# A change to a kernel

A Trainium2 kernel in raw Bass. Each change is traced through the code before it is run; then its result is given, and at the end why.

## The inputs

From the reference program:

~~~python
kernel_name = 'mk_xattn_ffn_d1_seqx_r4_acd5a2'
~~~

The reference program's inputs, by name, type and shape:

~~~text
x: float32 [16, 256, 256]
ctx_1024: float32 [16, 256, 256]
L0_xattn_Wq: float32 [256, 256]
L0_xattn_Wk: float32 [256, 256]
L0_xattn_Wv: float32 [256, 256]
L0_xattn_Wo: float32 [256, 256]
L0_ffn_gate_w: float32 [2, 256]
L0_ffn_w1: float32 [2, 256, 1024]
L0_ffn_b1: float32 [2, 1024]
L0_ffn_w2: float32 [2, 1024, 256]
L0_ffn_b2: float32 [2, 256]
L0_ffn_sw1: float32 [256, 1024]
L0_ffn_sb1: float32 [1024]
L0_ffn_sw2: float32 [1024, 256]
L0_ffn_sb2: float32 [256]
~~~

## The kernel

This version passes the check below. Parts that the changes do not touch are left out, as marked.

~~~python
from contextlib import ExitStack
import concourse.bass as bass
from concourse import mybir
ALU = mybir.AluOpType
ACT = mybir.ActivationFunctionType
AX_X = mybir.AxisListType.X
F32 = mybir.dt.float32
F32R = mybir.dt.float32r
BF16 = mybir.dt.bfloat16
P = 128
BATCH, SEQ, D = 16, 256, 256
HEADS, HD = 16, 16
PAIRS = HEADS // 2
BLOCK = 64
NBLK = SEQ // BLOCK
HIDDEN = 1024
EXPERTS = 3
DC = D // P
TT = SEQ // P
HT = HIDDEN // P
UNITS = EXPERTS * HT // 2
EPS = 1e-5
QSCALE = HD ** -0.5
SHIFT_ROW = 96
SROWS = 16
SCORE_STEPS = ((0,), (1, 2, 3), (4, 5, 6), (7, 8), (9, 10), (11, 12, 13), (14, 15))
PAIR_UP = {0: 6, 3: 7, 6: 8}
PAIR_DOWN = {1: 5, 4: 6, 7: 7}
S_JOBS = [("s", j) for j in range(PAIRS * TT)]
ST_JOBS = [("st", j) for j in range(HEADS)]
NEXT_JOBS = [("xT", 0), ("k", 0), ("q", 0), ("v", 0)]
CYCLE = (S_JOBS + [("mT", 0)] + NEXT_JOBS[:3] + ST_JOBS
         + [("at", 0), ("wo", 0), ("x2T", 0), NEXT_JOBS[3], ("mk", 0)])
WORK_BANKS = 3
BANK = {job: n % WORK_BANKS for n, job in enumerate(CYCLE)}
BANK["mk", 0] = WORK_BANKS - 1
EVACUATED = {
    "s": ("max_done", PAIRS * TT), "mT": ("m_lo", 1),
    "xT": ("xT_lo", 1), "k": ("k_lo", 1), "q": ("q_lo", 1), "v": ("v_copied", 1),
    "st": ("exp_done", HEADS), "at": ("at_lo", 1), "wo": ("x1_done", 1),
    "x2T": ("x2_lo", 1), "mk": ("mask_copied", 1),
}
PROJ_ORDER = (1, 0, 2, 3)
W1_PIECES = EXPERTS * DC * HIDDEN // 512
W2_PIECES = EXPERTS * HT // 2
EARLY_PIECES = 4
STAGES, LATE_STAGES = 7, 3
SLOTS = [n % STAGES for n in range(2 * STAGES)]
SLOTS += [n % LATE_STAGES for n in range(W1_PIECES + W2_PIECES - len(SLOTS))]
SEMS = (
# ... lines 51 to 61 left out
def R(ap):
    return ap.bitcast(F32R)
def flat(ap):
    return ap.rearrange("p a b -> p (a b)")
def xattn_ffn(nc, x, ctxT, wT, w1, w2, b1, b2, gate_w, ident, indicator, blocksum, headsum, out):
    with ExitStack() as ctx:
        def sb(name, shape, dt=F32):
            return ctx.enter_context(nc.sbuf_tensor(name, shape, dt))
        def ps(name, shape):
            return ctx.enter_context(nc.psum_tensor(name, shape, F32))
        sem = {name: ctx.enter_context(nc.semaphore(name)) for name in SEMS}
# ... lines 73 to 80 left out
        xin, x1, x1b = (sb(n, [P, TT, D]) for n in ("xin", "x1", "x1b"))
        xhat = sb("xhat", [P, TT, D])
        ctx_in = sb("ctx_in", [P, DC, SEQ])
        c_hi, c_lo = sb("c_hi_t", [P, DC, SEQ]), sb("c_lo_t", [P, DC, SEQ])
        a_hi, a_lo = sb("a_hi_t", [P, DC, SEQ]), sb("a_lo_t", [P, DC, SEQ])
        T = sb("T", [P, PAIRS, SEQ])
        qn = T[:, 0:4, :].rearrange("p (part c) t -> p part c t", part=2)
        kn = T[:, 4:8, :].rearrange("p (part c) t -> p part c t", part=2)
        QP, KP = sb("QP", [P, PAIRS, SEQ]), sb("KP", [P, PAIRS, 2, SEQ])
        V = sb("V", [P, TT, HEADS, 32])
        PT = sb("PT", [P, 4, TT, SEQ])
        nmax = sb("nmax", [P, TT, HEADS * NBLK])
        mT = sb("mT", [P, 2, P])
        X2 = sb("X2", [P, EXPERTS, 2, DC, SEQ])
        maskT = sb("maskT", [P, SEQ])
# ... lines 96 to 101 left out
        work = ps("work", [P, WORK_BANKS, 512])
        nd = ps("nd", [P, 2, 2, SEQ])
        hid, acc = ps("hid", [P, 2, 2, SEQ]), ps("acc", [P, TT, D])
        scratch_q = nc.dram_tensor("scratch_q", [2, D, SEQ], F32, kind="Internal").ap()
        scratch_k = nc.dram_tensor("scratch_k", [2, D, SEQ], F32, kind="Internal").ap()
        scratch_m = nc.dram_tensor("scratch_m", [2, HEADS * NBLK, SEQ], F32, kind="Internal").ap()
        def w1_piece(w, n):
            e, c, half = n // 4, n // 2 % 2, n % 2
            return w[:, e, c, 512 * half:512 * half + 512]
        def w2_piece(w, n):
            return w[:, 2 * n:2 * n + 2, :]
        pieces = [(w1_piece(w1, n), w1_piece(w1_hi, n), w1_piece(w1_lo, n)) for n in range(W1_PIECES)]
        pieces += [(w2_piece(w2, n), w2_piece(w2_hi, n), w2_piece(w2_lo, n)) for n in range(W2_PIECES)]
        def stage(n, like):
            s = (h32[:, 0], h32[:, 1], x1b[:, :, :], *(PT[:, k] for k in range(4)))[SLOTS[n]]
            s = flat(s)
            return s.rearrange("p (a b) -> p a b", a=2) if len(like.shape) == 3 else s
        def loaded(n):
            return sem[f"stage_loaded{SLOTS[n]}"], 16 * SLOTS[:n + 1].count(SLOTS[n])
        def by_vector(n):
            return n % 2 == 1 and n < 2 * STAGES
        def low_done(n):
            return (sem["stage_lo_dve" if by_vector(n) else "stage_lo_pool"],
                    sum(by_vector(m) == by_vector(n) for m in range(n + 1)))
        def unit_pieces(u):
            n = EARLY_PIECES + 2 * (u - 1)
            return range(n, min(n + 2, len(pieces))) if u else ()
        shared, first, second = (X2[:, e].rearrange("p h c t -> p (h c) t") for e in range(EXPERTS))
        def second_input(engine, queue, i):
            queue.wait_ge(sem["x2_lo"], i + 1)
            queue.wait_ge(sem["mask_copied"], i + 1)
            engine.tensor_tensor(R(second), shared, maskT[:, None, :].to_broadcast([P, 2 * DC, SEQ]),
                                 ALU.mult).then_inc(sem["x2_step"], 1)
        def first_input(engine, queue, i):
            queue.wait_ge(sem["x2_step"], i + 1)
            engine.tensor_tensor(R(first), shared, second, ALU.subtract).then_inc(sem["x2_masked"], 1)
        block = ctx.enter_context(nc.Block())
        @block.sync
        def _(sp):
            def load_x(n, first=False):
                if not first:
                    sp.wait_ge(sem["ln1_done"], n)
                sp.dma_start(xin[:, :, :], x[n].rearrange("(t p) d -> p t d", p=P)).then_inc(sem["x_loaded"], 16)
            def load_residual(n, first=False):
                if not first:
                    sp.wait_ge(sem["x1b_done"], n)
                sp.dma_start(x1[:, :, :], x[n].rearrange("(t p) d -> p t d", p=P)).then_inc(sem["res_loaded"], 16)
            def load_ctx(n, first=False):
                if not first:
                    sp.wait_ge(sem["c_lo"], n)
                sp.dma_start(ctx_in[:, :, :], ctxT[n].rearrange("(c p) t -> p c t", p=P)) \
                    .then_inc(sem["ctx_loaded"], 16)
            def bounce(n, part_done, parts, scratch, done):
                sp.wait_ge(sem[part_done], n + 1)
                sp.dma_start(scratch.rearrange("h (c p) t -> p h c t", p=P), parts).then_inc(sem[done], 16)
            def spread(bounced, q_bounced, k_bounced):
                sp.wait_ge(sem[k_bounced], bounced)
                for slot, part in enumerate((0, 0, 1)):
                    src = scratch_k[part].rearrange("(p s d) t -> s d p t", s=2, d=HD)
                    for s in range(2):
                        r = 48 * s + 16 * slot
                        sp.dma_start(KP[r:r + HD, :, s, :], src[s]).then_inc(sem["k_spread"], 16)
                sp.wait_ge(sem[q_bounced], bounced)
                for slot, part in enumerate((0, 1, 0)):
                    src = scratch_q[part].rearrange("(p s d) t -> s d p t", s=2, d=HD)
                    for s in range(2):
                        r = 48 * s + 16 * slot
                        sp.dma_start(QP[r:r + HD, :, :], src[s]).then_inc(sem["q_spread"], 16)
            def bounces(n):
                bounce(n, "k_lo", kn, scratch_k, "k_bounced")
                bounce(n, "q_lo", qn, scratch_q, "q_bounced")
            def shift(n):
                sp.wait_ge(sem["m_lo"], n + 1)
                rows = HEADS * NBLK
                for t in range(TT):
                    sp.dma_start(scratch_m[:, :, P * t:P * t + P].rearrange("h r q -> r h q"),
                                 mT[rows * t:rows * t + rows, :, :]).then_inc(sem["m_bounced"], 16)
                sp.wait_ge(sem["m_bounced"], 32 * n + 32)
                for part in range(2):
                    r = SHIFT_ROW + 8 * part
                    sp.dma_start(QP[r:r + 8, :, :], scratch_m[part].rearrange("(p r) t -> r p t", r=8)) \
                        .then_inc(sem["shift_spread"], 16)
            def store(n):
                sp.wait_ge(sem["y_done"], n + 1)
                sp.dma_start(out[n].rearrange("(t p) d -> p t d", p=P), x1b[:, :, :]).then_inc(sem["out_done"], 16)
            def iteration(i, ffn, more, loads=True):
                shift(i)
                if more:
# ... lines 190 to 192 left out
                if more:
                    assert HEADS == 16
                    sp.wait_ge(sem["st_full"], 16 * (i + 1))
                    spread(16 * (i + 1), "q_bounced", "k_bounced")
                if more and loads:
# ... lines 198 to 201 left out
            def load_projection(n):
                w = PROJ_ORDER[n]
                sp.dma_start(PT[:, w], wT[w]).then_inc(sem[f"proj_loaded{n}"], 16)
            load_x(0, first=True)
            load_projection(0)
            load_ctx(0, first=True)
            sp.dma_start(id32[:, :], ident).then_inc(sem["ident_loaded"], 16)
            load_projection(1)
            load_projection(2)
            load_projection(3)
            sp.dma_start(x1[SHIFT_ROW:SHIFT_ROW + SROWS, :, :], indicator).then_inc(sem["indicator_loaded"], 16)
            for dst, src in ((bias1[:, :], b1), (bsum[:, :], blocksum), (hsum[:, :, :], headsum),
                             (gate[:, :, :], bass.AP(tensor=gate_w.tensor, offset=0, ap=[[0, P], [D, 2], [1, D]])),
                             (maskT[:, :], bass.AP(tensor=b2.tensor, offset=0, ap=[[0, P], [1, D]])),
                             (flat(mT), bass.AP(tensor=b2.tensor, offset=D, ap=[[0, P], [1, D]])),
                             (bias2[:, :], bass.AP(tensor=b2.tensor, offset=2 * D, ap=[[0, P], [1, D]]))):
                sp.dma_start(dst, src).then_inc(sem["consts_loaded"], 16)
            bounce(0, "k_lo", kn, scratch_k, "first_k_bounced")
            bounce(0, "q_lo", qn, scratch_q, "first_q_bounced")
            sp.wait_ge(sem["zeroed"], 6)
            spread(16, "first_q_bounced", "first_k_bounced")
            sp.wait_ge(sem["consts_made"], 1)
            load_residual(0, first=True)
            load_ctx(1)
            load_x(1)
            iteration(0, False, True)
            with sp.Fori(1, BATCH - 2) as i:
                iteration(i, True, True)
            iteration(BATCH - 2, True, True, loads=False)
            iteration(BATCH - 1, True, False)
            store(BATCH - 1)
            sp.wait_ge(sem["out_done"], 16 * BATCH)
        @block.tensor
        def _(pe):
            def claim(i, job, more=True):
                same = [j for j in CYCLE if BANK[j] == BANK[job] and (more or j not in NEXT_JOBS)]
                at = same.index(job)
                before, iteration = (same[at - 1], i) if at else (same[-1], i - 1)
                name, count = EVACUATED[before[0]]
                n = iteration + 1 if before in NEXT_JOBS else iteration
                value = n * count + before[1] + 1
                if type(value) is not int or value > 0:
                    pe.wait_ge(sem[name], value)
                return work[:, BANK[job], :]
            def split_product(dst, stat, mov):
                steps = [(s, m) for c in range(len(stat)) for s, m in
                         ((stat[c][0], mov[c][0]), (stat[c][0], mov[c][1]), (stat[c][1], mov[c][0]))]
                for n, (s, m) in enumerate(steps):
                    mm = nc.tensor.matmul(dst, R(s), R(m), start=n == 0, stop=n == len(steps) - 1)
                return mm
            def front_xT(n, bank=None):
                bank = claim(n - 1, ("xT", 0)) if bank is None else bank
                pe.wait_ge(sem["ln1_done"], n + 1)
                for c in range(DC):
                    for t in range(TT):
                        mm = nc.tensor.transpose(bank[:, SEQ * c + P * t:SEQ * c + P * t + P],
                                                 xhat[:, t, P * c:P * c + P], id32[:, :])
                mm.then_inc(sem["xT_full"], 1)
            def front_project(n, name, w, src_hi, src_lo, ready, bank=None):
                bank = claim(n - 1, (name, 0)) if bank is None else bank
                pe.wait_ge(sem[ready], n + 1)
                for o in range(DC):
                    cols = slice(P * o, P * o + P)
                    mm = split_product(bank[:, SEQ * o:SEQ * o + SEQ],
                                       [(wp_hi[:, w, c, cols], wp_lo[:, w, c, cols]) for c in range(DC)],
                                       [(src_hi[:, c, :], src_lo[:, c, :]) for c in range(DC)])
                mm.then_inc(sem[f"{name}_full"], 1)
            def front_v(n, bank=None):
                bank = claim(n - 1, ("v", 0)) if bank is None else bank
                for t in range(TT):
                    rows = slice(P * t, P * t + P)
                    mm = split_product(bank[:, D * t:D * t + D],
                                       [(c_hi[:, c, rows], c_lo[:, c, rows]) for c in range(DC)],
                                       [(wp_hi[:, 2, c, :], wp_lo[:, 2, c, :]) for c in range(DC)])
                mm.then_inc(sem["v_full"], 1)
            def scores(i, j):
                bank = claim(i, ("s", j))
                if j == 0:
                    pe.wait_ge(sem["q_spread"], 96 * i + 96)
                    pe.wait_ge(sem["k_spread"], 96 * i + 96)
                t, p = j // PAIRS, j % PAIRS
                nc.tensor.matmul(bank, R(QP[0:SHIFT_ROW, p, P * t:P * t + P]), R(KP[0:SHIFT_ROW, p, :, :]),
                                 start=True, stop=True).then_inc(sem["s_full"], 1)
            def maxima(i):
                bank = claim(i, ("mT", 0))
                pe.wait_ge(sem["max_done"], PAIRS * TT * (i + 1))
                nc.tensor.transpose(bank[:, 0:P], nmax[:, :, :].rearrange("q t r -> q (t r)"), id32[:, :]) \
                    .then_inc(sem["mT_full"], 1)
            def scores_t(i, j, more):
                bank = claim(i, ("st", j), more)
                if j == 0:
                    pe.wait_ge(sem["shift_spread"], 32 * i + 32)
                p, s = j // 2, j % 2
                for t in range(TT):
                    mm = nc.tensor.matmul(bank[:, SEQ * t:SEQ * t + SEQ], R(KP[:, p, s, P * t:P * t + P]),
                                          R(QP[:, p, :]), start=True, stop=True)
                mm.then_inc(sem["st_full"], 1)
            def values(i, p):
                if p == 0:
                    pe.wait_ge(sem["v_copied"], i + 1)
                if p >= 2:
                    pe.wait_ge(sem["t_done"], PAIRS * i + p - 1)
                pe.wait_ge(sem["exp_done"], HEADS * i + 2 * p + 2)
                for kind in range(2):
                    for s in range(2):
                        for t in range(TT):
                            r = 32 * (2 * s + t)
                            mm = nc.tensor.matmul(nd[r:r + 32, p % 2, kind, :],
                                                  V[:, t, 2 * p + s, :] if kind == 0 else bsum[:, :],
                                                  PT[:, (2 * p + s) % 4, t, :], start=True, stop=True)
                mm.then_inc(sem["pv_done"], 1)
            def attention_out(i, more):
                bank = claim(i, ("at", 0), more).rearrange("p (c t) -> p c t", c=DC)
                pe.wait_ge(sem["t_done"], PAIRS * (i + 1))
                pairs = T[:, :, :].rearrange("p (c q) t -> p q c t", c=DC)
                for r in range(NBLK):
                    queries = slice(BLOCK * r, BLOCK * r + BLOCK)
                    for q in range(4):
                        mm = nc.tensor.matmul(bank[32 * q:32 * q + 32, :, queries], hsum[:, r, :],
                                              pairs[:, q, :, queries], start=True, stop=True)
                mm.then_inc(sem["at_full"], 1)
            def project_out(i, more):
                bank = claim(i, ("wo", 0), more)
# ... lines 325 to 335 left out
            def prep_tokens(i, more):
                bank = claim(i, ("x2T", 0), more)
                pe.wait_ge(sem["ln2_done"], i + 1)
                for c in range(DC):
                    for t in range(TT):
                        mm = nc.tensor.transpose(bank[:, SEQ * c + P * t:SEQ * c + P * t + P],
                                                 xhat[:, t, P * c:P * c + P], id32[:, :])
                mm.then_inc(sem["x2T_full"], 1)
            def prep_mask(i, more):
                bank = claim(i, ("mk", 0), more)
                pe.wait_ge(sem["diag_done"], i + 1)
                nc.tensor.matmul(bank[:, 0:SEQ], ones16[:, :], diag[:, :, :], start=True, stop=True) \
                    .then_inc(sem["mk_full"], 1)
            def ffn_up(n, u):
                if u == 0:
                    pe.wait_ge(sem["x2_lo"], n + 1)
                if u == HT // 2:
                    pe.wait_ge(sem["x2_masked"], n + 1)
                if u >= 2:
                    pe.wait_ge(sem["relu_done"], 2 * (UNITS * n + u - 1))
                for a in range(2):
                    e, t = (2 * u + a) // HT, (2 * u + a) % HT
                    cols = slice(P * t, P * t + P)
                    mm = split_product(hid[:, u % 2, a, :],
                                       [(w1_hi[:, e, c, cols], w1_lo[:, e, c, cols]) for c in range(DC)],
                                       [(X2[:, e, 0, c, :], X2[:, e, 1, c, :]) for c in range(DC)])
                mm.then_inc(sem["hid_full"], 1)
            def ffn_down(n, u):
                if u == 0 and type(n) is int and n > 0:
                    pe.wait_ge(sem["y_done"], n)
                for h, parts, ready in ((hh, (w2_hi, w2_lo), "relu_done"), (hl, (w2_hi,), "hl_done")):
                    for a in range(2):
                        pe.wait_ge(sem[ready], 2 * (UNITS * n + u) + a + 1)
                        for t in range(TT):
                            for w in parts:
                                first = u == 0 and h is hh and a == 0 and t == 0 and w is w2_hi
                                mm = nc.tensor.matmul(acc[:, t, :], R(h[:, u % 2, a, P * t:P * t + P]),
                                                      R(w[:, 2 * u + a, :]), start=first,
                                                      stop=u == UNITS - 1 and h is hl and a == 1,
                                                      skip_group_check=True)
                mm.then_inc(sem["w2_done"], 1)
            def iteration(i, ffn, more):
                def up(u):
                    if ffn:
                        ffn_up(i - 1, u)
                def down(u):
                    if ffn:
                        ffn_down(i - 1, u)
                for step, jobs in enumerate(SCORE_STEPS):
                    for j in jobs:
                        scores(i, j)
                    if step % 2 == 0:
                        up(step // 2 + 1)
                    else:
                        down(step // 2)
                maxima(i)
                down(3)
# ... lines 393 to 397 left out
                    front_project(i + 1, "q", 0, a_hi, a_lo, "xT_lo")
                down(4)
                if not more:
                    up(6)
                    down(5)
                scores_t(i, 0, more)
                scores_t(i, 1, more)
                for p in range(PAIRS):
                    if p in PAIR_UP and (more or p > 0):
                        up(PAIR_UP[p])
                    if p in PAIR_DOWN and (more or p > 1):
                        down(PAIR_DOWN[p])
                    if p + 1 < PAIRS:
                        scores_t(i, 2 * p + 2, more)
                        scores_t(i, 2 * p + 3, more)
                    values(i, p)
                up(9)
                down(8)
                attention_out(i, more)
                up(10)
                project_out(i, more)
# ... lines 419 to 425 left out
                if not ffn:
                    pe.wait_ge(*low_done(2 * STAGES - 1))
                    pe.wait_ge(*low_done(len(pieces) - 1))
                ffn_up(i, 0)
                prep_mask(i, more)
            pe.wait_ge(sem["ident_loaded"], 16)
            front_xT(0, work[:, 2, :])
            pe.wait_ge(sem["proj_lo"], 1)
            front_project(0, "k", 1, c_hi, c_lo, "c_lo", flat(nd[:, 1]))
            pe.wait_ge(sem["proj_lo"], 2)
            front_project(0, "q", 0, a_hi, a_lo, "xT_lo", flat(nd[:, 0]))
            pe.wait_ge(sem["proj_lo"], 3)
            front_v(0, flat(acc))
            pe.wait_ge(sem["consts_made"], 1)
# ... lines 440 to 450 left out
        def _(act):
            def high(i, full, src, dst, done, scale=1.0):
                act.wait_ge(sem[full], i + 1)
                nc.scalar.activation(R(dst), src, ACT.Copy, scale=scale).then_inc(sem[done], 1)
            def work_bank(name, shape="p (c t) -> p c t"):
                return work[:, BANK[(name, 0)], :].rearrange(shape, c=2)
            def front_x(n, src_x=None):
                high(n, "xT_full", work_bank("xT") if src_x is None else src_x, a_hi[:, :, :], "xT_hi")
            def front_qk(n, src_q=None, src_k=None):
                high(n, "k_full", work_bank("k") if src_k is None else src_k, kn[:, 0], "k_hi")
                high(n, "q_full", work_bank("q") if src_q is None else src_q, qn[:, 0], "q_hi", QSCALE)
            def front_v(n, src_v=None):
                src_v = work_bank("v") if src_v is None else src_v
                act.wait_ge(sem["v_full"], n + 1)
                for b in range(2):
                    rows = slice(BLOCK * b, BLOCK * b + BLOCK)
                    last = nc.scalar.activation(V[rows, :, :, HD * b:HD * b + HD],
                                                src_v[rows].rearrange("p t (h d) -> p t h d", h=HEADS), ACT.Copy)
                last.then_inc(sem["v_copied"], 1)
            def context_high(n):
                act.wait_ge(sem["ctx_loaded"], 16 * n + 16)
                if type(n) is not int or n > 0:
                    act.wait_ge(sem["v_full"], n)
                nc.scalar.activation(R(c_hi[:, :, :]), ctx_in[:, :, :], ACT.Copy).then_inc(sem["c_hi"], 1)
            def split_high(n):
                act.wait_ge(*loaded(n))
                nc.scalar.activation(R(pieces[n][1]), stage(n, pieces[n][1]), ACT.Copy).then_inc(sem["stage_hi"], 1)
            def exps(i, j):
                act.wait_ge(sem["st_full"], HEADS * i + j + 1)
                if j % 2 == 0:
                    act.wait_ge(sem["pv_done"], PAIRS * i + max(j // 2 - 1, 0))
                nc.scalar.activation(PT[:, j % 4].rearrange("p t q -> p (t q)"), work[:, BANK[("st", j)], :],
                                     ACT.Exp).then_inc(sem["exp_done"], 1)
            def relu(n, u):
                act.wait_ge(sem["hid_full"], UNITS * n + u + 1)
                if u >= 2:
                    act.wait_ge(sem["hl_done"], 2 * (UNITS * n + u - 1))
                    act.wait_ge(sem["w2_done"], UNITS * n + u - 1)
                for a in range(2):
                    k = 2 * u + a
                    for dst in (h32[:, u % 2, a, :], R(hh[:, u % 2, a, :])):
                        last = nc.scalar.activation(dst, hid[:, u % 2, a, :], ACT.Relu, bias=bias1[:, k:k + 1])
                    last.then_inc(sem["relu_done"], 1)
            def unit(i, u, ffn):
                if ffn:
                    relu(i - 1, u)
                else:
                    for n in unit_pieces(u):
                        split_high(n)
            def iteration(i, ffn, more):
# ... lines 501 to 525 left out
                unit(i, 11, ffn)
                act.wait_ge(sem["x2T_full"], i + 1)
                nc.scalar.activation(R(X2[:, 0, 0]), work_bank("x2T"), ACT.Copy).then_inc(sem["x2_hi"], 1)
                if more:
                    front_v(i + 1)
                relu(i, 0)
            def projection_high(n):
                w = PROJ_ORDER[n]
                act.wait_ge(sem[f"proj_loaded{n}"], 16)
                nc.scalar.activation(R(wp_hi[:, w]), PT[:, w], ACT.Copy).then_inc(sem["proj_hi"], 1)
            projection_high(0)
            context_high(0)
            projection_high(1)
            front_x(0, work[:, 2, :].rearrange("p (c t) -> p c t", c=2))
            front_qk(0, nd[:, 0], nd[:, 1])
            projection_high(2)
            projection_high(3)
            act.wait_ge(sem["zeroed"], 6)
            front_v(0, acc[:, :, :])
            for n in range(EARLY_PIECES):
                split_high(n)
            iteration(0, False, True)
            with act.Fori(1, BATCH - 1) as i:
                iteration(i, True, True)
# ... lines 550 to 553 left out
        def _(dve):
            def low(i, hi_done, src, hi, dst, done, scale=1.0):
                dve.wait_ge(sem[hi_done], i + 1)
                nc.vector.scalar_tensor_tensor(out=R(dst), in0=src, scalar=scale, in1=hi, op0=ALU.mult,
                                               op1=ALU.subtract).then_inc(sem[done], 1)
            def work_bank(name):
                return work[:, BANK[(name, 0)], :].rearrange("p (c t) -> p c t", c=2)
            def norm_stats(i, src, which):
                step = f"ln{which + 1}_step"
                for t in range(TT):
                    last = nc.vector.bn_stats(stats[:, which, t, :], src[:, t, :])
                last.then_inc(sem[step], 1)
                dve.wait_ge(sem[step], 2 * i + 1)
                nc.vector.memset(pause[0:1, :], 0.0)
                for t in range(TT):
                    last = nc.vector.bn_aggr(mv[:, which, t, :], stats[:, which, t, :])
                last.then_inc(sem[step], 1)
            def norm_apply(i, src, which):
                dve.wait_ge(sem[f"rstd{which + 1}_done"], i + 1)
                for t in range(TT):
                    last = nc.vector.tensor_scalar(xhat[:, t, :], src[:, t, :], mv[:, which, t, 0:1],
                                                   rstd[:, which, t:t + 1], ALU.subtract, ALU.mult)
                last.then_inc(sem[f"ln{which + 1}_done"], 1)
            def norm1_stats(n):
                dve.wait_ge(sem["x_loaded"], 16 * n + 16)
                norm_stats(n, xin, 0)
            def norm1_apply(n):
                if type(n) is not int or n > 1:
                    dve.wait_ge(sem["x2T_full"], n - 1)
                norm_apply(n, xin, 0)
            def front_xT(n, src=None):
                low(n, "xT_hi", work_bank("xT") if src is None else src, a_hi[:, :, :], a_lo[:, :, :], "xT_lo")
            def front_qk(n, src_q=None, src_k=None):
                low(n, "k_hi", work_bank("k") if src_k is None else src_k, kn[:, 0], kn[:, 1], "k_lo")
                low(n, "q_hi", work_bank("q") if src_q is None else src_q, qn[:, 0], qn[:, 1], "q_lo", QSCALE)
            def maximum(i, j):
                dve.wait_ge(sem["s_full"], PAIRS * TT * i + j + 1)
                t, p = j // PAIRS, j % PAIRS
                nc.vector.tensor_reduce(nmax[:, t, 8 * p:8 * p + 8],
                                        work[:, BANK[("s", j)], :].rearrange("q (b k) -> q b k", k=BLOCK),
                                        AX_X, ALU.max, negate=True).then_inc(sem["max_done"], 1)
            def divide(i, p):
                dve.wait_ge(sem["pv_done"], PAIRS * i + p + 1)
                nc.vector.reciprocal(T[:, p, :], nd[:, p % 2, 1, :]).then_inc(sem["inverted"], 1)
                dve.wait_ge(sem["inverted"], PAIRS * i + p + 1)
                nc.vector.tensor_tensor(T[:, p, :], nd[:, p % 2, 0, :], T[:, p, :], ALU.mult) \
                    .then_inc(sem["t_done"], 1)
            def residual(i):
                dve.wait_ge(sem["wo_full"], i + 1)
                dve.wait_ge(sem["res_loaded"], 16 * i + 16)
                nc.vector.tensor_tensor(x1[:, :, :], work_bank("wo"), x1[:, :, :], ALU.add) \
                    .then_inc(sem["x1_done"], 1)
            def norm2_stats(i):
                dve.wait_ge(sem["x1_done"], i + 1)
                norm_stats(i, x1, 1)
            def norm2_apply(i, more):
                if more:
                    dve.wait_ge(sem["xT_full"], i + 2)
                norm_apply(i, x1, 1)
            def gate_scores(i):
                dve.wait_ge(sem["ln2_done"], i + 1)
                for e in range(2):
                    for t in range(TT):
                        last = nc.vector.tensor_tensor_reduce(
                            out=PT[:, e, t, :], in0=xhat[:, t, :], in1=gate[:, e, :], scale=1.0, scalar=0.0,
                            op0=ALU.mult, op1=ALU.add, accum_out=gsc[:, e, t:t + 1])
                last.then_inc(sem["gate_step"], 1)
            def choose(i):
                dve.wait_ge(sem["gate_step"], 2 * i + 1)
                nc.vector.tensor_tensor(mask[:, :], gsc[:, 1, :], gsc[:, 0, :], ALU.is_gt) \
                    .then_inc(sem["gate_step"], 1)
                dve.wait_ge(sem["gate_step"], 2 * i + 2)
                for t in range(TT):
                    last = nc.vector.tensor_scalar(diag[:, t, :], id16[:, :], mask[:, t:t + 1], None, ALU.mult)
                last.then_inc(sem["diag_done"], 1)
            def shared_low(i):
                low(i, "x2_hi", work_bank("x2T"), X2[:, 0, 0], X2[:, 0, 1], "x2_lo")
            def finish(n):
                dve.wait_ge(sem["w2_done"], UNITS * n + UNITS)
                dve.wait_ge(sem["x1b_done"], n + 1)
                nc.vector.tensor_tensor(x1b[:, :, :], acc[:, :, :], x1b[:, :, :], ALU.add) \
                    .then_inc(sem["y_done"], 1)
            def split_low(n):
                dve.wait_ge(sem["stage_hi"], n + 1)
                _, hi, lo = pieces[n]
                nc.vector.tensor_tensor(R(lo), stage(n, lo), hi, ALU.subtract).then_inc(sem["stage_lo_dve"], 1)
            def unit(i, u, ffn):
                if not ffn:
                    for n in unit_pieces(u):
                        if by_vector(n):
                            split_low(n)
            def iteration(i, ffn, more):
# ... lines 646 to 677 left out
                if ffn:
                    finish(i - 1)
                dve.wait_ge(sem["mk_full"], i + 1)
                nc.vector.tensor_copy(maskT[:, :], work[:, BANK[("mk", 0)], 0:SEQ]).then_inc(sem["mask_copied"], 1)
            def projection_low(n):
                w = PROJ_ORDER[n]
                dve.wait_ge(sem["proj_hi"], n + 1)
                nc.vector.tensor_tensor(R(wp_lo[:, w]), PT[:, w], wp_hi[:, w], ALU.subtract) \
                    .then_inc(sem["proj_lo"], 1)
# ... lines 687 to 690 left out
            front_xT(0, work[:, 2, :].rearrange("p (c t) -> p c t", c=2))
            front_qk(0, nd[:, 0], nd[:, 1])
            projection_low(2)
            projection_low(3)
            dve.wait_ge(sem["indicator_loaded"], 16)
            dve.wait_ge(sem["consts_loaded"], 16 * 7)
            dve.wait_ge(sem["zeroed"], 6)
            rows = slice(SHIFT_ROW, SHIFT_ROW + SROWS)
            for s in range(2):
                nc.vector.tensor_copy(R(KP[rows, :, s, :]), x1[rows, s, None, :].to_broadcast([SROWS, PAIRS, SEQ]))
            nc.vector.tensor_copy(id16[:, :], id32[:, :])
            nc.vector.tensor_tensor(bias2[:, :], bias2[:, :], maskT[:, :], ALU.add).then_inc(sem["bias_summed"], 1)
            dve.wait_ge(sem["bias_summed"], 1)
            nc.vector.tensor_tensor(bias2[:, :], bias2[:, :], flat(mT), ALU.add) \
                .then_inc(sem["consts_made"], 1)
            for n in range(EARLY_PIECES):
                if by_vector(n):
# ... lines 708 to 716 left out
        def _(pool):
            def context_low(n):
                pool.wait_ge(sem["c_hi"], n + 1)
                nc.gpsimd.tensor_tensor(R(c_lo[:, :, :]), ctx_in[:, :, :], c_hi[:, :, :], ALU.subtract) \
                    .then_inc(sem["c_lo"], 1)
            def reciprocal_deviation(i, which):
                pool.wait_ge(sem[f"ln{which + 1}_step"], 2 * i + 2)
                nc.gpsimd.tensor_tensor(veps[:, which, :], mv[:, which, :, 1], eps[:, :], ALU.add) \
                    .then_inc(sem[f"veps{which + 1}_done"], 1)
                pool.wait_ge(sem[f"veps{which + 1}_done"], i + 1)
                nc.gpsimd.tensor_tensor(rstd[:, which, :], veps[:, which, :], power[:, :], ALU.pow) \
                    .then_inc(sem[f"rstd{which + 1}_done"], 1)
            def hidden_low(n, u):
                for a in range(2):
                    pool.wait_ge(sem["relu_done"], 2 * (UNITS * n + u) + a + 1)
                    nc.gpsimd.tensor_tensor(R(hl[:, u % 2, a]), h32[:, u % 2, a], hh[:, u % 2, a],
                                            ALU.subtract).then_inc(sem["hl_done"], 1)
            def add_bias(i):
                pool.wait_ge(sem["x1_done"], i + 1)
                pool.wait_ge(sem["ln2_done"], i + 1)
                pool.wait_ge(sem["out_done"], 16 * i)
                nc.gpsimd.tensor_tensor(x1b[:, :, :], x1[:, :, :], bias2[:, None, :].to_broadcast([P, TT, D]),
                                        ALU.add).then_inc(sem["x1b_done"], 1)
            def load(n):
                if SLOTS[n] in SLOTS[:n]:
                    last = max(m for m in range(n) if SLOTS[m] == SLOTS[n])
                    pool.wait_ge(*low_done(last))
                elif SLOTS[n] >= LATE_STAGES:
                    pool.wait_ge(sem["proj_lo"], 2 if SLOTS[n] < LATE_STAGES + 2 else 4)
                pool.dma_start(stage(n, pieces[n][0]), pieces[n][0]).then_inc(loaded(n)[0], 16)
            def split_low(n):
                pool.wait_ge(sem["stage_hi"], n + 1)
                _, hi, lo = pieces[n]
                nc.gpsimd.tensor_tensor(R(lo), stage(n, lo), hi, ALU.subtract).then_inc(sem["stage_lo_pool"], 1)
            def split_and_load(n):
                if not by_vector(n):
                    split_low(n)
                if SLOTS[n] in SLOTS[n + 1:]:
                    load(SLOTS.index(SLOTS[n], n + 1))
            def beside(n, u):
                if u == 0:
                    second_input(nc.gpsimd, pool, n)
                if u == 1:
                    first_input(nc.gpsimd, pool, n)
                if u == 3:
                    add_bias(n)
            def iteration(i, ffn, more):
# ... lines 764 to 773 left out
                        reciprocal_deviation(i + 1, 0)
                        context_low(i + 1)
                if not ffn:
                    reciprocal_deviation(i, 1)
            nc.gpsimd.memset(power[:, :], -0.5).then_inc(sem["zeroed"], 1)
            nc.gpsimd.memset(eps[:, :], EPS).then_inc(sem["zeroed"], 1)
            nc.gpsimd.memset(KP[:, :, :, :], 0.0).then_inc(sem["zeroed"], 1)
            pool.wait_ge(sem["zeroed"], 3)
            reciprocal_deviation(0, 0)
            context_low(0)
            for n in range(LATE_STAGES + 2):
                load(n)
            nc.gpsimd.memset(QP[:, :, :], 0.0).then_inc(sem["zeroed"], 1)
            nc.gpsimd.memset(V[:, :, :, :], 0.0).then_inc(sem["zeroed"], 1)
            nc.gpsimd.memset(ones16[:, :], 1.0).then_inc(sem["zeroed"], 1)
            for n in range(LATE_STAGES + 2, STAGES):
                load(n)
            for n in range(EARLY_PIECES):
                split_and_load(n)
# ... lines 793 to 800 left out
def kernel(**inputs):
    import numpy as np
    import concourse.bacc as bacc
    from concourse.bass_utils import run_bass_kernel_spmd
    def lay(a):
        return np.ascontiguousarray(a)
    def cols(w):
        w = np.asarray(w)
        return w.reshape(-1, P, w.shape[-1]).transpose(1, 0, 2)
# ... lines 810 to 814 left out
                seen[r, min(c, NBLK - 1)] += 1
    part = np.arange(P)
    blocksum = (part[:, None] // BLOCK == np.arange(32)[None] // HD).astype(np.float32)
    same = ((part[:, None] // 64 == np.arange(32)[None] // HD)
            & (part[:, None] % HD == np.arange(32)[None] % HD))
    headsum = seen.T[part // HD % NBLK][:, :, None] * same[:, None, :]
    indicator = np.zeros((2, 2, NBLK, 2, SEQ), np.float32)
    for s in range(2):
        for b in range(NBLK):
            indicator[:, s, b, s, BLOCK * b:BLOCK * b + BLOCK] = 1.0
    w1 = [inputs["L0_ffn_sw1"], inputs["L0_ffn_w1"][0], inputs["L0_ffn_w1"][1]]
    w2 = [inputs["L0_ffn_sw2"], inputs["L0_ffn_w2"][0], inputs["L0_ffn_w2"][1]]
    b1 = [inputs["L0_ffn_sb1"], inputs["L0_ffn_b1"][0], inputs["L0_ffn_b1"][1]]
    b2 = [inputs["L0_ffn_sb2"], inputs["L0_ffn_b2"][0], inputs["L0_ffn_b2"][1]]
    arrays = {
        "x": lay(inputs["x"]),
        "ctxT": lay(np.asarray(inputs["ctx_1024"]).transpose(0, 2, 1)),
        "wT": lay(np.stack([cols(np.asarray(inputs[f"L0_xattn_W{n}"]).T) for n in "qkvo"])),
        "w1": lay(np.stack([cols(w) for w in w1], axis=1)),
        "w2": lay(np.concatenate([cols(w) for w in w2], axis=1)),
        "b1": lay(np.concatenate([np.asarray(b).reshape(-1, P).T for b in b1], axis=1)),
        "b2": lay(np.stack([np.asarray(b) for b in b2])),
        "gate_w": lay(inputs["L0_ffn_gate_w"]),
        "ident": np.eye(P, dtype=np.float32),
        "indicator": lay(indicator.reshape(SROWS, 2, SEQ)),
        "blocksum": lay(blocksum),
        "headsum": lay(headsum),
    }
    nc = bacc.Bacc("TRN2", target_bir_lowering=False, num_devices=1)
    args = [nc.dram_tensor(name, a.shape, F32, kind="ExternalInput").ap() for name, a in arrays.items()]
    out = nc.dram_tensor("out", (BATCH, SEQ, D), F32, kind="ExternalOutput").ap()
# ... lines 846 to 849 left out
~~~

## The check

Each version is built for the chip and then run in the instruction-level simulator with its race detector on. The run must end, and the outputs must be finite and agree with the reference within bounds. A version can fail by a data race, a semaphore race, a deadlock, NaN or inf, wrong values, a read of memory that it has not written, or a refusal by the build. The simulator fills memory that was never written with NaN and refuses most reads of bytes that still belong to an earlier tile.

## Change 1, to the kernel above

~~~diff
--- before.py
+++ after.py
@@ -21,19 +21,21 @@
 UNITS = EXPERTS * HT // 2
 EPS = 1e-5
 QSCALE = HD ** -0.5
-SHIFT_ROW = 96
-SROWS = 16
-SCORE_STEPS = ((0,), (1, 2, 3), (4, 5, 6), (7, 8), (9, 10), (11, 12, 13), (14, 15))
+HROW = 64
+SLOTS3 = 3 * HD
+ROWS = SLOTS3 + 2 * NBLK
+DOUBLES = PAIRS * TT // 2
+SCORE_STEPS = ((0,), (1,), (2,), (3,), (4, 5), (6,), (7,))
 PAIR_UP = {0: 6, 3: 7, 6: 8}
 PAIR_DOWN = {1: 5, 4: 6, 7: 7}
-S_JOBS = [("s", j) for j in range(PAIRS * TT)]
+S_JOBS = [("s", j) for j in range(2 * DOUBLES) if j // 2 % 2 == 0]
 ST_JOBS = [("st", j) for j in range(HEADS)]
 NEXT_JOBS = [("xT", 0), ("k", 0), ("q", 0), ("v", 0)]
 CYCLE = (S_JOBS + [("mT", 0)] + NEXT_JOBS[:3] + ST_JOBS
          + [("at", 0), ("wo", 0), ("x2T", 0), NEXT_JOBS[3], ("mk", 0)])
 WORK_BANKS = 3
-BANK = {job: n % WORK_BANKS for n, job in enumerate(CYCLE)}
-BANK["mk", 0] = WORK_BANKS - 1
+BANK = {job: job[1] % 2 for job in S_JOBS}
+BANK |= {job: (n + WORK_BANKS - 1) % WORK_BANKS for n, job in enumerate(CYCLE[len(S_JOBS):])}
 EVACUATED = {
     "s": ("max_done", PAIRS * TT), "mT": ("m_lo", 1),
     "xT": ("xT_lo", 1), "k": ("k_lo", 1), "q": ("q_lo", 1), "v": ("v_copied", 1),
@@ -86,7 +88,7 @@
         T = sb("T", [P, PAIRS, SEQ])
         qn = T[:, 0:4, :].rearrange("p (part c) t -> p part c t", part=2)
         kn = T[:, 4:8, :].rearrange("p (part c) t -> p part c t", part=2)
-        QP, KP = sb("QP", [P, PAIRS, SEQ]), sb("KP", [P, PAIRS, 2, SEQ])
+        QP, KP = sb("QP", [P, PAIRS, SEQ]), sb("KP", [P, PAIRS, SEQ])
         V = sb("V", [P, TT, HEADS, 32])
         PT = sb("PT", [P, 4, TT, SEQ])
         nmax = sb("nmax", [P, TT, HEADS * NBLK])
@@ -105,6 +107,7 @@
         scratch_q = nc.dram_tensor("scratch_q", [2, D, SEQ], F32, kind="Internal").ap()
         scratch_k = nc.dram_tensor("scratch_k", [2, D, SEQ], F32, kind="Internal").ap()
         scratch_m = nc.dram_tensor("scratch_m", [2, HEADS * NBLK, SEQ], F32, kind="Internal").ap()
+        shift_rows = scratch_m.rearrange("h (b s p) t -> s (h b) p t", s=2, b=NBLK)
         def w1_piece(w, n):
             e, c, half = n // 4, n // 2 % 2, n % 2
             return w[:, e, c, 512 * half:512 * half + 512]
@@ -159,13 +162,13 @@
                 for slot, part in enumerate((0, 0, 1)):
                     src = scratch_k[part].rearrange("(p s d) t -> s d p t", s=2, d=HD)
                     for s in range(2):
-                        r = 48 * s + 16 * slot
-                        sp.dma_start(KP[r:r + HD, :, s, :], src[s]).then_inc(sem["k_spread"], 16)
+                        r = HROW * s + HD * slot
+                        sp.dma_start(KP[r:r + HD, :, :], src[s]).then_inc(sem["k_spread"], 16)
                 sp.wait_ge(sem[q_bounced], bounced)
                 for slot, part in enumerate((0, 1, 0)):
                     src = scratch_q[part].rearrange("(p s d) t -> s d p t", s=2, d=HD)
                     for s in range(2):
-                        r = 48 * s + 16 * slot
+                        r = HROW * s + HD * slot
                         sp.dma_start(QP[r:r + HD, :, :], src[s]).then_inc(sem["q_spread"], 16)
             def bounces(n):
                 bounce(n, "k_lo", kn, scratch_k, "k_bounced")
@@ -177,9 +180,9 @@
                     sp.dma_start(scratch_m[:, :, P * t:P * t + P].rearrange("h r q -> r h q"),
                                  mT[rows * t:rows * t + rows, :, :]).then_inc(sem["m_bounced"], 16)
                 sp.wait_ge(sem["m_bounced"], 32 * n + 32)
-                for part in range(2):
-                    r = SHIFT_ROW + 8 * part
-                    sp.dma_start(QP[r:r + 8, :, :], scratch_m[part].rearrange("(p r) t -> r p t", r=8)) \
+                for s in range(2):
+                    r = HROW * s + SLOTS3
+                    sp.dma_start(QP[r:r + 2 * NBLK, :, :], shift_rows[s]) \
                         .then_inc(sem["shift_spread"], 16)
             def store(n):
                 sp.wait_ge(sem["y_done"], n + 1)
@@ -209,7 +212,7 @@
             load_projection(1)
             load_projection(2)
             load_projection(3)
-            sp.dma_start(x1[SHIFT_ROW:SHIFT_ROW + SROWS, :, :], indicator).then_inc(sem["indicator_loaded"], 16)
+            sp.dma_start(x1[:, 0, :], indicator).then_inc(sem["indicator_loaded"], 16)
             for dst, src in ((bias1[:, :], b1), (bsum[:, :], blocksum), (hsum[:, :, :], headsum),
                              (gate[:, :, :], bass.AP(tensor=gate_w.tensor, offset=0, ap=[[0, P], [D, 2], [1, D]])),
                              (maskT[:, :], bass.AP(tensor=b2.tensor, offset=0, ap=[[0, P], [1, D]])),
@@ -218,9 +221,8 @@
                 sp.dma_start(dst, src).then_inc(sem["consts_loaded"], 16)
             bounce(0, "k_lo", kn, scratch_k, "first_k_bounced")
             bounce(0, "q_lo", qn, scratch_q, "first_q_bounced")
-            sp.wait_ge(sem["zeroed"], 6)
+            sp.wait_ge(sem["consts_made"], 1)
             spread(16, "first_q_bounced", "first_k_bounced")
-            sp.wait_ge(sem["consts_made"], 1)
             load_residual(0, first=True)
             load_ctx(1)
             load_x(1)
@@ -274,28 +276,43 @@
                                        [(c_hi[:, c, rows], c_lo[:, c, rows]) for c in range(DC)],
                                        [(wp_hi[:, 2, c, :], wp_lo[:, 2, c, :]) for c in range(DC)])
                 mm.then_inc(sem["v_full"], 1)
-            def scores(i, j):
-                bank = claim(i, ("s", j))
-                if j == 0:
+            def scores(i, d):
+                if d % 2 == 0:
+                    banks = [claim(i, ("s", 2 * d + s)) for s in range(2)]
+                else:
+                    banks = [flat(nd[:, s]) for s in range(2)]
+                    if d > 1:
+                        pe.wait_ge(sem["max_done"], 2 * (DOUBLES * i + d - 1))
+                    elif type(i) is not int or i > 0:
+                        pe.wait_ge(sem["t_done"], PAIRS * i)
+                if d == 0:
                     pe.wait_ge(sem["q_spread"], 96 * i + 96)
                     pe.wait_ge(sem["k_spread"], 96 * i + 96)
-                t, p = j // PAIRS, j % PAIRS
-                nc.tensor.matmul(bank, R(QP[0:SHIFT_ROW, p, P * t:P * t + P]), R(KP[0:SHIFT_ROW, p, :, :]),
-                                 start=True, stop=True).then_inc(sem["s_full"], 1)
+                t, g = d // (PAIRS // 2), d % (PAIRS // 2)
+                for n in range(2):
+                    for s in range(2):
+                        rows = slice(HROW * s, HROW * s + SLOTS3)
+                        mm = nc.tensor.matmul(banks[s][:, SEQ * n:SEQ * n + SEQ],
+                                              R(QP[rows, 2 * g + n, P * t:P * t + P]), R(KP[rows, 2 * g + n, :]),
+                                              start=True, stop=True)
+                        if n == 1:
+                            mm.then_inc(sem["s_full"], 1)
             def maxima(i):
                 bank = claim(i, ("mT", 0))
-                pe.wait_ge(sem["max_done"], PAIRS * TT * (i + 1))
+                pe.wait_ge(sem["max_done"], 2 * DOUBLES * (i + 1))
                 nc.tensor.transpose(bank[:, 0:P], nmax[:, :, :].rearrange("q t r -> q (t r)"), id32[:, :]) \
                     .then_inc(sem["mT_full"], 1)
-            def scores_t(i, j, more):
-                bank = claim(i, ("st", j), more)
-                if j == 0:
+            def scores_t(i, p, more):
+                banks = [claim(i, ("st", 2 * p + s), more) for s in range(2)]
+                if p == 0:
                     pe.wait_ge(sem["shift_spread"], 32 * i + 32)
-                p, s = j // 2, j % 2
                 for t in range(TT):
-                    mm = nc.tensor.matmul(bank[:, SEQ * t:SEQ * t + SEQ], R(KP[:, p, s, P * t:P * t + P]),
-                                          R(QP[:, p, :]), start=True, stop=True)
-                mm.then_inc(sem["st_full"], 1)
+                    for s in range(2):
+                        rows = slice(HROW * s, HROW * s + ROWS)
+                        mm = nc.tensor.matmul(banks[s][:, SEQ * t:SEQ * t + SEQ], R(KP[rows, p, P * t:P * t + P]),
+                                              R(QP[rows, p, :]), start=True, stop=True)
+                        if t == TT - 1:
+                            mm.then_inc(sem["st_full"], 1)
             def values(i, p):
                 if p == 0:
                     pe.wait_ge(sem["v_copied"], i + 1)
@@ -382,8 +399,8 @@
                     if ffn:
                         ffn_down(i - 1, u)
                 for step, jobs in enumerate(SCORE_STEPS):
-                    for j in jobs:
-                        scores(i, j)
+                    for d in jobs:
+                        scores(i, d)
                     if step % 2 == 0:
                         up(step // 2 + 1)
                     else:
@@ -401,15 +418,13 @@
                     up(6)
                     down(5)
                 scores_t(i, 0, more)
-                scores_t(i, 1, more)
                 for p in range(PAIRS):
                     if p in PAIR_UP and (more or p > 0):
                         up(PAIR_UP[p])
                     if p in PAIR_DOWN and (more or p > 1):
                         down(PAIR_DOWN[p])
                     if p + 1 < PAIRS:
-                        scores_t(i, 2 * p + 2, more)
-                        scores_t(i, 2 * p + 3, more)
+                        scores_t(i, p + 1, more)
                     values(i, p)
                 up(9)
                 down(8)
@@ -540,7 +555,7 @@
             front_qk(0, nd[:, 0], nd[:, 1])
             projection_high(2)
             projection_high(3)
-            act.wait_ge(sem["zeroed"], 6)
+            act.wait_ge(sem["zeroed"], 4)
             front_v(0, acc[:, :, :])
             for n in range(EARLY_PIECES):
                 split_high(n)
@@ -587,10 +602,13 @@
                 low(n, "k_hi", work_bank("k") if src_k is None else src_k, kn[:, 0], kn[:, 1], "k_lo")
                 low(n, "q_hi", work_bank("q") if src_q is None else src_q, qn[:, 0], qn[:, 1], "q_lo", QSCALE)
             def maximum(i, j):
-                dve.wait_ge(sem["s_full"], PAIRS * TT * i + j + 1)
-                t, p = j // PAIRS, j % PAIRS
-                nc.vector.tensor_reduce(nmax[:, t, 8 * p:8 * p + 8],
-                                        work[:, BANK[("s", j)], :].rearrange("q (b k) -> q b k", k=BLOCK),
+                dve.wait_ge(sem["s_full"], 2 * DOUBLES * i + j + 1)
+                d, s = j // 2, j % 2
+                t, g = d // (PAIRS // 2), d % (PAIRS // 2)
+                bank = work[:, BANK["s", j], :] if d % 2 == 0 else flat(nd[:, s])
+                nc.vector.tensor_reduce(nmax[:, t, :].rearrange("q (b s p) -> q s p b", s=2, b=NBLK)
+                                        [:, s, 2 * g:2 * g + 2, :],
+                                        bank.rearrange("q (n b k) -> q n b k", k=BLOCK, b=NBLK),
                                         AX_X, ALU.max, negate=True).then_inc(sem["max_done"], 1)
             def divide(i, p):
                 dve.wait_ge(sem["pv_done"], PAIRS * i + p + 1)
@@ -694,10 +712,8 @@
             projection_low(3)
             dve.wait_ge(sem["indicator_loaded"], 16)
             dve.wait_ge(sem["consts_loaded"], 16 * 7)
-            dve.wait_ge(sem["zeroed"], 6)
-            rows = slice(SHIFT_ROW, SHIFT_ROW + SROWS)
-            for s in range(2):
-                nc.vector.tensor_copy(R(KP[rows, :, s, :]), x1[rows, s, None, :].to_broadcast([SROWS, PAIRS, SEQ]))
+            dve.wait_ge(sem["zeroed"], 4)
+            nc.vector.tensor_copy(R(KP[:, :, :]), x1[:, 0, None, :].to_broadcast([P, PAIRS, SEQ]))
             nc.vector.tensor_copy(id16[:, :], id32[:, :])
             nc.vector.tensor_tensor(bias2[:, :], bias2[:, :], maskT[:, :], ALU.add).then_inc(sem["bias_summed"], 1)
             dve.wait_ge(sem["bias_summed"], 1)
@@ -777,13 +793,11 @@
                     reciprocal_deviation(i, 1)
             nc.gpsimd.memset(power[:, :], -0.5).then_inc(sem["zeroed"], 1)
             nc.gpsimd.memset(eps[:, :], EPS).then_inc(sem["zeroed"], 1)
-            nc.gpsimd.memset(KP[:, :, :, :], 0.0).then_inc(sem["zeroed"], 1)
-            pool.wait_ge(sem["zeroed"], 3)
+            pool.wait_ge(sem["zeroed"], 2)
             reciprocal_deviation(0, 0)
             context_low(0)
             for n in range(LATE_STAGES + 2):
                 load(n)
-            nc.gpsimd.memset(QP[:, :, :], 0.0).then_inc(sem["zeroed"], 1)
             nc.gpsimd.memset(V[:, :, :, :], 0.0).then_inc(sem["zeroed"], 1)
             nc.gpsimd.memset(ones16[:, :], 1.0).then_inc(sem["zeroed"], 1)
             for n in range(LATE_STAGES + 2, STAGES):
@@ -818,10 +832,10 @@
     same = ((part[:, None] // 64 == np.arange(32)[None] // HD)
             & (part[:, None] % HD == np.arange(32)[None] % HD))
     headsum = seen.T[part // HD % NBLK][:, :, None] * same[:, None, :]
-    indicator = np.zeros((2, 2, NBLK, 2, SEQ), np.float32)
-    for s in range(2):
-        for b in range(NBLK):
-            indicator[:, s, b, s, BLOCK * b:BLOCK * b + BLOCK] = 1.0
+    indicator = np.zeros((2, HROW, SEQ), np.float32)
+    for n in range(2 * NBLK):
+        b = n % NBLK
+        indicator[:, SLOTS3 + n, BLOCK * b:BLOCK * b + BLOCK] = 1.0
     w1 = [inputs["L0_ffn_sw1"], inputs["L0_ffn_w1"][0], inputs["L0_ffn_w1"][1]]
     w2 = [inputs["L0_ffn_sw2"], inputs["L0_ffn_w2"][0], inputs["L0_ffn_w2"][1]]
     b1 = [inputs["L0_ffn_sb1"], inputs["L0_ffn_b1"][0], inputs["L0_ffn_b1"][1]]
@@ -836,7 +850,7 @@
         "b2": lay(np.stack([np.asarray(b) for b in b2])),
         "gate_w": lay(inputs["L0_ffn_gate_w"]),
         "ident": np.eye(P, dtype=np.float32),
-        "indicator": lay(indicator.reshape(SROWS, 2, SEQ)),
+        "indicator": lay(indicator.reshape(P, SEQ)),
         "blocksum": lay(blocksum),
         "headsum": lay(headsum),
     }
~~~

### Trace

1. Hunks in order.
- Constants: `HROW` 64, `SLOTS3` 48, `ROWS` 56, `DOUBLES` 8; `S_JOBS` = j in {0,1,4,5,8,9,12,13}; `BANK` rebuilt.
- `KP` becomes [128, 8, 256]; new view `shift_rows`.
- `spread`: rows 64s+16·slot in `KP`, `QP`.
- `shift`: rows 64s+48..+55 of `QP`.
- Indicator loads into `x1[:, 0, :]`.
- First `spread` waits on `consts_made` instead of `zeroed`.
- `scores(i, d)`: even d in `work` banks 0 and 1, odd d in `nd`; waits on `max_done`, `t_done`.
- `scores_t(i, p)`: two banks per call, row tiles at 0 and 64; callers adjusted.
- `zeroed` waits 6→4, 3→2; the memsets of `KP` and `QP` removed.
- `maximum`: new source bank and new `nmax` layout.
- DVE copy fills all of `KP`; host indicator reshaped to [128, 256].

2. Bank table. After `S_JOBS`, position n maps to (n+2)%3: mT 2, xT 0, k 1, q 2, st j → j%3, at 1, wo 2, x2T 0, v 1, mk 2.
- Bank 0: s0, s4, s8, s12, xT, st0, 3, 6, 9, 12, 15, x2T.
- Bank 1: s1, s5, s9, s13, k, st1, 4, 7, 10, 13, at, v.
- Bank 2: mT, q, st2, 5, 8, 11, 14, wo, mk.
`claim` for s4 waits `max_done` ≥ 16i+0+1, the reduce of j=0. For s0 it waits `x2_lo` ≥ i. For s1 the previous job is v with iteration i−1, so n=i and `v_copied` ≥ i+1, given by `front_v(i)` on ScalarE at the end of the previous iteration. xT follows s12: `max_done` ≥ 16i+13. mT follows mk: `mask_copied` ≥ i. With `more` false, st0 follows s12, st1 follows s13, st2 follows mT (`m_lo` ≥ i+1). `max_done` still counts 16 per iteration, matching `EVACUATED["s"]`.

3. Does `scores_t` deadlock now that it claims two banks at once? p=1 claims st2 (`q_lo` ≥ i+2) and st3 (`exp_done` ≥ 16i+1). p=2 claims st4 (exp 1) and st5 (exp 2, needing `pv_done` ≥ 8i+0). p=3 is issued before `values(i,2)` and claims st7, which needs exp 4 and so `pv_done` ≥ 8i+1, from `values(i,0)`, already issued. p=7 needs exp 12 and `pv_done` ≥ 8i+5; `values(i,4)` precedes it. No cycle arises.

4. Row tiles. The Trainium skill, PSUM — Partial Sum Buffer, forbids different row tiles in one bank at once. In `scores` s=0 always writes `banks[0]` and s=1 `banks[1]`; each half of `nd` is 2×256×4 = 2 KiB, one bank. Where a bank changes row tile, as bank 0 from st0 (s=0) to st3 (s=1), the claim on `exp_done` separates them. Start partitions 0 and 64 with K=48 or 56 are legal positions, each output is 256 columns, and every matmul has `start=True, stop=True` with no accumulation, so clearing bits in the shared bank harms nothing.

5. `nd` reuse, steady state. d=3 waits `max_done` ≥ 2(8i+2) = 16i+4, covering j=2,3, the readers of d=1; d=7 waits 16i+12, covering j=10,11. For i>0, d=1 waits `t_done` ≥ 8i, the last `divide`. Does `values(i,0)` overwrite `nd` before reduces j=14,15? `maxima` waits `max_done` ≥ 16(i+1) on the TensorE queue first, which closes it. `s_full` rises in the order (d,s=0),(d,s=1), i.e. j=2d+s, and the Trainium skill, TensorE: Matmul & The Clock Gate, states that matmuls complete in program order, so the increment on n=1 covers n=0.

6. `nd` at i=0, d=1: no wait is issued. The prologue put k in `nd[:,1]` and q in `nd[:,0]`, read by ScalarE `high` and VectorE `low`. Is the overwrite ordered? d=0 waits `q_spread` ≥ 96 and `k_spread` ≥ 96. These DMAs follow `first_q_bounced`/`first_k_bounced`, which follow `sp.wait_ge(sem["q_lo"], 1)` and `k_lo`; `low` waits on `q_hi`/`k_hi` before its own read. The chain reaches both readers, and d=1 is issued after d=0. In the loop i is a register starting at 1, so `t_done` ≥ 8i is always waited there.

7. Shift layout. `maximum` writes `nmax[q, t, b·16 + s·8 + p]`; the source is [q, n, b, k] and the output [q, p=2g+n, b], shapes [128,2,4] after reducing k. Over s∈{0,1}, g∈0..3, t∈{0,1} all 128 columns are written. After the transpose, row r of `scratch_m[h]` is column r. `shift_rows` reads "h (b s p) t": h steps 64·256, b steps 16·256 with 4 values, so (h b) merges to one step. Row n = 4h+b of the shift lands on `QP[64s+48+n]`. The indicator row 48+n is 1 on block n%4 = b, for both halves. High and low parts together add −max of the key's own block, as before. Pair p, head s: `src[s]` with "(p s d)" gives head 2p+s, the job index `2p+s` used by `exps` and `values`. Indices agree. The split of `mT` lies in the left-out part of `iteration`; its shape is unchanged.

8. Removed memsets: who writes what is read? `QP` reads: rows 0–47 and 64–111 in `scores`, written by `spread` (slots at 0,16,32 and 64,80,96); rows 48–55 and 112–119 in `scores_t`, written by `shift` and guarded by `shift_spread` ≥ 32i+32. Rows 56–63 and 120–127 are never read. `KP` is written whole by the VectorE copy from `x1[:,0]`, loaded for all 128 partitions, then rows 0–47 and 64–111 are overwritten by `spread`.

9. Is the copy into `KP` ordered before the `spread` DMAs on the same rows? The copy carries no increment. Two VectorE instructions later comes `bias_summed`, a wait on it, then `consts_made`, on which SP waits before `spread`. The Trainium skill, VectorE: DVE Perf Modes, states that a following op does not start until the previous pipe has emptied and that one intervening op removes stale reads; here three later ops and a semaphore wait lie between. The same chain guards `load_residual(0)` over `x1` and the TensorE read of the indicator rows (`pe.wait_ge(sem["consts_made"], 1)`). No cycle: `consts_made` needs only loads, `proj_hi` and `zeroed`, none behind `spread`.

10. `zeroed` counts: power 1, eps 2, V 3, ones16 4. Pool waits for 2 before issuing the later memsets, so only two increments can meet it; 4 is the total. `ones16` and `V` stay covered through `zeroed` ≥ 4 on VectorE and ScalarE.

11. DMA against matmul on `QP`/`KP`. `spread` for i+1 waits `st_full` ≥ 16(i+1); eight calls give two increments each, 16. `shift(i)` waits `m_lo` ≥ i+1, behind `maxima(i)`, which follows all `scores_t(i−1)`. Spread and shift counts remain 96 and 32. `KP` shrinks by 8 KiB per partition.

12. `SCORE_STEPS` keeps seven steps, so `up`/`down` indices hold. The VectorE order of `maximum` lies in the left-out `iteration` and cannot be traced. The printed reduces wait only on `s_full`, and `relu` and `hidden_low` do not depend on them.

13. No certain fault was found. The riskiest new access is the unsemaphored whole-`KP` copy against the first `spread`, closed by `sp.wait_ge(sem["consts_made"], 1)`; next is the i=0 overwrite of `nd`, closed by the `q_spread`/`k_spread` waits. A residual risk lies in a bank conflict between row tiles and in the left-out queue orders. The forecast is a pass.

Verdict before the run: it passes the check (chance of passing: 66 in 100).

### Result

The version failed with a data race.

~~~text
PsumBankConflict: PSUM bank conflict (core 0): PE WRITE(acc) and the earlier DVE READ(acc) both use PSUM bank 7, partitions 0-31, and nothing orders them: the earlier instruction is DVE instruction #155 and engine PE is only synchronized with DVE instructions through #154.
Prior Instruction I-3198 : DVE TensorTensor wait:S[x1b_done]>=R[DVE_DVE___fori_3002_i_snap_3005] out=[dt.float32@x1b_set:[[512, 128], [1, 512]]] in=[dt.float32@acc_set:[[512, 128], [1, 512]], dt.float32@x1b_set:[[512, 128], [1, 512]]] op=AluOpType.add  update:S[y_done]++1
Current Instruction I-605 :  PE Matmult wait:S[relu_done]>=R[PE_tmp_602] out=[dt.float32@acc_set:[[512, 128], [1, 256]]] in=[dt.float32r@w2_hi_set:[[6144, 128], [1, 256]], dt.float32r@hh_set:[[1024, 128], [1, 128]]] start_tensor_calc=True stop_tensor_calc=False tile_size=(128, 128) tile_position=(0, 0) 
~~~

## Trying a fix

The message pairs `finish` on VectorE, instruction #155 reading `acc` and raising `y_done`, with the first `ffn_down` matmul (`start_tensor_calc=True`) writing `acc`, PSUM bank 7. TensorE is ordered only through #154. In the loop `n` is `i - 1`, not an int, so `type(n) is int` suppresses the `y_done` wait. Previously s2 sat in bank 2 after `mk`; its claim waited `mask_copied` >= i, signalled after `finish(i-2)`, before `down(0)`. The new `S_JOBS` and `BANK` lines put scores in banks 0 and 1. Before `down(0)` their claims and d=1 wait only for `x2_lo`, `v_copied` and `t_done`; `mask_copied` moves to `maxima`. A repair must order unit 0 after `finish(n-1)`. Waiting for `y_done` >= n where `acc` is reopened keeps the bank table.

~~~diff
--- before.py
+++ after.py
@@ -379,5 +379,5 @@
                 mm.then_inc(sem["hid_full"], 1)
             def ffn_down(n, u):
-                if u == 0 and type(n) is int and n > 0:
+                if u == 0 and (type(n) is not int or n > 0):
                     pe.wait_ge(sem["y_done"], n)
                 for h, parts, ready in ((hh, (w2_hi, w2_lo), "relu_done"), (hl, (w2_hi,), "hl_done")):
~~~

The wait now covers loop iterations, so `finish(n-1)` has read `acc` before the `start` matmul. At i=1 the threshold is zero and holds at once. Later, `finish(i-2)` needs only `w2_done` from matmuls already queued in the preceding iteration, so no cycle arises. All `y_done` increments come from VectorE in order. The remaining risk is another ordering lost with the old bank-2 claim, or a last-iteration fault hidden by this stop; no printed line shows one. Chance of passing: 86 in 100.

The patched version passed the check.

The run confirms the cause: one printed line changed and the conflict is gone, though the patched version was not run on a chip. The patch cures the fault, keeps the whole change and gives up only the unsafe overlap of `acc`. The "needs only `w2_done`" written before this run is false: `finish` also has `dve.wait_ge(sem["x1b_done"], n + 1)`. That count is raised by `add_bias(n)`. The last `ffn_down` calls of an iteration and the order of the VectorE and Pool queues stand in left-out lines, so that no cycle arises rests on the run, which ended without deadlock.

## Why change 1 failed

The rule that decides the case is in the page cited in step 4, PSUM — Partial Sum Buffer: two engines may not be in one bank and quadrant at once, so their accesses need an ordering. Before the change these lines were protected only by accident inside the loop, through waits of the score jobs before `down(0)`, such as the one that opened bank 2 for the third score job.

A chip is exposed too (not run). The PSUM page cited in step 4 states that such an overlap is not arbitrated, raises an error and mostly gives the reader wrong data.

The trace in hindsight. No step visited `acc`. Step 2 listed the new waits, including "mT follows mk: `mask_copied` ≥ i", but never set them against the old table.

Step 12 opened with "`SCORE_STEPS` keeps seven steps, so `up`/`down` indices hold". That says nothing of whether `ffn_down` guards its own buffers. Step 6 checked that `t_done` is waited when `i` is a register, but the same question was not put to `y_done`. The printed tail of the VectorE `iteration` (`finish(i - 1)`, then `mask_copied`) shows what the moved wait had carried. Step 13's "No certain fault was found" follows from this gap. Step 12 also said that `relu` and `hidden_low` do not depend on the reduces; that holds only for their own waits, since `up(2)` is issued after `scores(i, 2)`, whose claims wait on `max_done`.

Step 9 leaned on the VectorE pipe flush, which the page it cited says is not a data-visibility fence. The patched version keeps those lines. Its "`consts_made` needs only loads, `proj_hi` and `zeroed`" is also incomplete: `front_xT(0)` and `front_qk(0)` stand earlier in the VectorE queue and wait for `xT_hi`, `k_hi` and `q_hi`. None of these waits for `spread`, so its conclusion of no cycle stands. The counts in steps 2, 3, 5 and 11 recount correctly.

To carry over. When a change reassigns PSUM banks or regroups jobs whose waits are derived from a table, compare the old and new waits at each point of the engine's queue and ask what else each moved wait ordered. A guard under `type(n) is int` issues nothing inside a register loop.
